# A change to a kernel

A Trainium2 kernel in Tile. Each change is traced through the code before it is run; then its result is given, and at the end why.

## The inputs

The reference program's inputs, by name, type and shape:

~~~text
x: float32 [8, 64, 64, 256]
L0_conv_w_qkv: float32 [256, 512]
L0_conv_b_qkv: float32 [512]
L0_conv_dw_kernel: float32 [3, 3, 256, 1]
L0_conv_dw_bias: float32 [256]
L0_conv_w_out: float32 [256, 256]
L0_conv_b_out: float32 [256]
L1_conv_wf: float32 [256, 32]
L1_conv_bf: float32 [32]
L1_conv_uf: float32 [1, 32]
L1_conv_wg: float32 [256, 32]
L1_conv_bg: float32 [32]
L1_conv_ug: float32 [1, 32]
L1_conv_wh: float32 [256, 32]
L1_conv_bh: float32 [32]
L1_conv_uh: float32 [1, 32]
L1_conv_wv: float32 [32, 256]
L1_conv_bv: float32 [256]
L1_conv_uv: float32 [1, 256]
L1_conv_gamma: float32 [1]
~~~

## The kernel

This version passes the check below. Parts that the changes do not touch are left out, as marked.

~~~python
from collections import defaultdict, deque
from contextlib import ExitStack
from functools import cache, partial
from types import SimpleNamespace
import concourse.bass as bass
import concourse.tile as tile
from concourse import mybir
from concourse._compat import with_exitstack
from concourse.masks import make_identity
F32 = mybir.dt.float32
I32 = mybir.dt.int32
AF = mybir.ActivationFunctionType
ALU = mybir.AluOpType
AX = mybir.AxisListType
P = 128
C = 256
H = W = 64
N = H * W
TB = 512
NB = N // TB
D = 32
NQ = P // D
L2_EPS = 1e-12
SUM_MAX, SUM_MIN = 1e20, 1e-20
# ... lines 25 to 34 stand in the diff
    def __init__(self, pieces, due=0, needs=(), after=(), ready=0, bank=False):
        self.pieces, self.due, self.ready = deque(pieces), due, ready
        self.needs, self.after, self.bank = list(needs), list(after), bank
        self.done, self.end, self.first = False, 0.0, None
    def begin(self):
        return max((n.end for n in self.needs), default=0.0)
    def work(self, engine):
        return sum(d for _, chain in self.pieces for e, d in chain if e == engine)
class Flow:
    def __init__(self):
        self.t = 0
        self.clock = dict(pe=0.0, act=0.0, dve=0.0)
        self.lanes = dict(pe=[], turn=[], act=[], dve=[], sp=[])
        self.open = None
        self.held = None
        self.exp_end = 0.0
    def add(self, lane, *args, **kw):
        task = Task(*args, **kw)
        task.lane = lane
        self.lanes[lane].append(task)
        return task
    def run(self, task):
        fn, chain = task.pieces.popleft()
# ... lines 58 to 84 left out
    def fill_pe(self, late):
        limit = self.exp_end + LAG - DRAIN
        begun = self.clock["pe"]
        while True:
# ... lines 89 to 92 left out
            total, rate = 0.0, 0.0
# ... lines 94 to 97 left out
            for k in sorted(tasks, key=lambda k: (k is not self.open, k.due)):
                chain = dict(k.pieces[0][1])
# ... lines 100 to 119 left out
    def fill_dve(self):
        until = self.clock["pe"]
        while self.clock["dve"] < until:
            now = self.clock["dve"]
            tasks = self.waiting("dve")
            ready = [k for k in tasks if k.begin() <= now + 0.05]
# ... lines 126 to 132 left out
    def step(self, scores, values):
# ... lines 134 to 142 left out
        for task in sorted(self.waiting("turn"), key=lambda k: k.due):
# ... lines 144 to 148 left out
        self.held = values
# ... lines 150 to 154 left out
        for task in self.waiting("sp"):
# ... lines 156 to 161 left out
def part_of(n, terms):
    w = TB // HALVES
    return n % terms, slice(n // terms * w, (n // terms + 1) * w)
def product(nc, out, lhsT, rhs, start=True, stop=True):
    for r in range(lhsT.shape[1] // D):
        nc.tensor.matmul(out[quad(r), :], lhsT=lhsT[:, quad(r)], rhs=rhs, start=start, stop=stop)
# ... lines 168 to 186 left out
):
    nc = tc.nc
    B = xT.shape[0]
    PSUM = bass.MemoryType.PSUM
    const = ctx.enter_context(tc.tile_pool(name="const", bufs=1))
    ps_mm = ctx.enter_context(tc.tile_pool(name="ps_mm", bufs=2, space=PSUM))
    def mm_tile(name):
        return ps_mm.tile([P, TB], F32, tag="mm", name=name)
    ident = const.tile([P, P], F32, name="ident")
    make_identity(nc, ident)
    ones = const.tile([P, P], F32, name="ones")
    nc.gpsimd.memset(ones, 1.0)
    wqkv_sb = const.tile([P, 2, 2 * C], F32, name="wqkv_sb")
    nc.sync.dma_start(out=wqkv_sb, in_=w_qkv.rearrange("(k p) m -> p k m", p=P))
    bqkv_sb = const.tile([P, 4], F32, name="bqkv_sb")
    nc.sync.dma_start(out=bqkv_sb, in_=b_qkv)
    dw_sb = const.tile([P, 2, 9], F32, name="dw_sb")
    nc.scalar.dma_start(out=dw_sb, in_=dw)
    nc.vector.tensor_scalar_mul(dw_sb, dw_sb, 1.0 / 6.0)
    dwb_sb = const.tile([P, 2], F32, name="dwb_sb")
    nc.scalar.dma_start(out=dwb_sb, in_=dw_bias)
    wout_sb = const.tile([P, 2, C], F32, name="wout_sb")
# ... lines 209 to 216 stand in the diff
        prep = prep_ctx.enter_context(tc.tile_pool(name="prep", bufs=2))
        def rows(ap, n, name):
            t = prep.tile([P, n], F32, name=name, bufs=1)
            nc.scalar.dma_start(out=t, in_=ap.to_broadcast([P, n]))
            return t
        u_r = [rows(ufgh[z], D, f"u_r{z}") for z in range(3)]
        uv_r = rows(uv, C, "uv_r")
        gam = rows(gamma, 1, "gam")
        raw = prep.tile([P, 2, 3, D], F32, name="raw", bufs=1)
        for z in range(3):
            nc.scalar.dma_start(
                out=raw[:, :, z, :], in_=wfgh[z].rearrange("(k p) m -> p k m", p=P)
            )
        bout_c = prep.tile([P, 2], F32, name="bout_c", bufs=1)
# ... lines 231 to 237 stand in the diff
            nc.scalar.dma_start(out=wv_raw[quad(r), :], in_=wv)
        def rsqrt_of(total, name):
            t = prep.tile([P, 1], F32, tag="sn_t", name=f"{name}_t")
            nc.vector.tensor_scalar_max(t, total, L2_EPS)
            nc.scalar.activation(t, t, AF.Sqrt)
            r = prep.tile([P, 1], F32, tag="sn_r", name=f"{name}_r")
            nc.vector.reciprocal(r, t)
            return r
        def inv_sigma(name, w3, u_r, kp):
            kc, n = len(w3), w3[0].shape[1]
            prod = prep.tile([P, C], F32, tag="sn_p", name=f"{name}_p")
            pv = prod[:kp, : kc * n].rearrange("p (k n) -> p k n", k=kc)
            for k in range(kc):
                nc.vector.tensor_mul(pv[:, k, :], w3[k], u_r[:kp, :])
            a = prep.tile([P, 2], F32, tag="sn_a", name=f"{name}_a")
            nc.vector.tensor_reduce(a[:kp, :kc], pv, AX.X, ALU.add)
            a2 = prep.tile([P, 2], F32, tag="sn_a2", name=f"{name}_a2")
            nc.vector.tensor_mul(a2[:kp, :kc], a[:kp, :kc], a[:kp, :kc])
            pa = mm_tile(f"{name}_pa")
            nc.tensor.matmul(
                pa[:, :kc], lhsT=ones[:kp, :], rhs=a2[:kp, :kc], start=True, stop=True
            )
            ss = prep.tile([P, 1], F32, tag="sn_s", name=f"{name}_s")
            nc.vector.tensor_reduce(ss, pa[:, :kc], AX.X, ALU.add)
            ra = rsqrt_of(ss, f"{name}_a")
            va = prep.tile([P, 2], F32, tag="sn_v", name=f"{name}_v")
            nc.vector.tensor_scalar_mul(va[:kp, :kc], a[:kp, :kc], ra[:kp])
            vb = prep.tile([P, 2, P], F32, tag="sn_vb", name=f"{name}_vb")
            for k in range(kc):
                nc.vector.tensor_scalar_mul(vb[:kp, k, :], ones[:kp, :], va[:kp, k : k + 1])
            pb = mm_tile(f"{name}_pb")
            for k in range(kc):
                nc.tensor.matmul(
                    pb[:, :n], lhsT=vb[:kp, k, :], rhs=w3[k], start=(k == 0), stop=(k == kc - 1)
                )
            bs = prep.tile([P, C], F32, tag="sn_b", name=f"{name}_b")
            nc.vector.tensor_copy(bs[:, :n], pb[:, :n])
            nc.vector.tensor_mul(prod[:, :n], bs[:, :n], bs[:, :n])
            nc.vector.tensor_reduce(ss, prod[:, :n], AX.X, ALU.add)
            rb = rsqrt_of(ss, f"{name}_b")
            nc.vector.tensor_scalar_mul(prod[:, :n], bs[:, :n], rb)
            nc.vector.tensor_mul(prod[:, :n], prod[:, :n], bs[:, :n])
            sg = prep.tile([P, 1], F32, tag="sn_g", name=f"{name}_g")
            nc.vector.tensor_reduce(sg, prod[:, :n], AX.X, ALU.add)
            inv = prep.tile([P, 1], F32, tag="sn_i", name=f"{name}_i")
            nc.vector.reciprocal(inv, sg)
            return inv
        for z in range(3):
            inv = inv_sigma("fgh"[z], [raw[:, k, z, :] for k in range(2)], u_r[z], P)
            nc.vector.tensor_scalar_mul(raw[:, :, z, :], raw[:, :, z, :], inv)
        fgh = raw.rearrange("p k z d -> p k (z d)")
        woutT = prep.tile([P, 2, C], F32, name="woutT", bufs=1)
        for k in range(2):
            pt = mm_tile(f"wt_{k}")
            for m in range(2):
                nc.tensor.transpose(
                    pt[:, m * P : (m + 1) * P], wout_sb[:, m, k * P : (k + 1) * P], ident
                )
            nc.vector.tensor_copy(woutT[:, k, :], pt[:, :C])
        for m in range(2):
            pw = mm_tile(f"wc_{m}")
            for k in range(2):
                nc.tensor.matmul(
                    pw[:, : 3 * D],
                    lhsT=woutT[:, k, m * P : (m + 1) * P],
                    rhs=fgh[:, k, :],
                    start=(k == 0),
                    stop=(k == 1),
# ... lines 306 to 326 stand in the diff
        pools = ExitStack()
        sfx = "e" if exact else ""
        out_bufs = 1 if exact else 2
        state = pools.enter_context(tc.tile_pool(name=f"state{sfx}", bufs=1))
        xpool = pools.enter_context(tc.tile_pool(name=f"xpool{sfx}", bufs=2))
        work = pools.enter_context(tc.tile_pool(name=f"work{sfx}", bufs=2))
        dram = pools.enter_context(
            tc.tile_pool(name=f"dram{sfx}", bufs=2, space=bass.MemoryType.DRAM)
        )
        ptp = pools.enter_context(tc.tile_pool(name=f"ptp{sfx}", bufs=3))
        ps_sc = pools.enter_context(tc.tile_pool(name=f"ps_sc{sfx}", bufs=1, space=PSUM))
        ps_av = pools.enter_context(tc.tile_pool(name=f"ps_av{sfx}", bufs=1, space=PSUM))
# ... lines 339 to 345 stand in the diff
        def sc_tile(name):
            return all_scores
        def weights_of(sc, name, scale):
            pt = ptp.tile([P, NQ, TB], F32, tag="pt", name=name)
            nc.scalar.activation(pt, sc, AF.Exp, scale=scale)
            return pt
        def reciprocals(pz, rt, name):
            zt = work.tile([P, TB], F32, tag="zt", name=f"zt_{name}", bufs=1)
            nc.vector.transpose(zt, pz)
            z = zt.rearrange("p (b j) -> p b j", j=D)[:, :, 0]
            nc.vector.reciprocal(rt, z)
            rr = work.tile([P, TB], F32, tag="rr", name=f"rr_{name}", bufs=1)
            nc.vector.transpose(
                rr.rearrange("p (b j) -> p b j", j=D),
                rt.unsqueeze(2).to_broadcast([P, TB // D, D]),
            )
            return rr
        def negated_rows(negm, name):
            pm = mm_tile(f"pm_{name}")
            for r in range(NQ):
                for c in range(4):
                    nc.tensor.matmul(
                        pm[r * D : r * D + 1, c * P : (c + 1) * P],
                        lhsT=negm[:, c, r : r + 1],
                        rhs=ident,
                        start=True,
                        stop=True,
                    )
            nm = work.tile([P, TB], F32, tag="nm", name=f"nm_{name}", bufs=1)
            for r in range(NQ):
                row = slice(r * D, r * D + 1)
                nc.vector.tensor_copy(nm[row, :], pm[row, :])
            return nm
        def image(b):
# ... lines 380 to 386 stand in the diff
            def load(i):
                xt[i] = xpool.tile([P, 2, TB], F32, tag="x", name=f"x_{b}_{i}")
                nc.sync.dma_start(out=xt[i], in_=load_x(b, i))
            def project(i, m, n):
                if n == 0:
                    part[i, m] = mm_tile(f"pq_{b}_{i}_{m}")
                pq = part[i, m]
                k, cols = part_of(n, 2)
                product(
                    nc, pq[:, cols], wqkv_sb[:, k, m * P : (m + 1) * P], xt[i][:, k, cols],
                    k == 0, k == 1,
                )
                if n < 2 * HALVES - 1:
                    return
                bias = bqkv_sb[:, m : m + 1]
                if m == 0:
                    qh[i] = work.tile([P, TB], F32, tag="qh", name=f"qh_{b}_{i}")
                    nc.scalar.activation(qh[i], pq, AF.Identity, bias=bias)
                elif m == 1:
                    for wq in range(2):
                        nc.scalar.activation(
# ... lines 408 to 414 left out
                            bias=bias,
# ... lines 416 to 419 left out
                else:
                    kn[i] = work.tile([P, TB], F32, tag="kn", name=f"kn_{b}_{i}", bufs=1)
                    nc.scalar.activation(kn[i], pq, AF.Identity, bias=bias)
                    nc.scalar.activation(
# ... lines 424 to 426 left out
                        bias=bias,
                    )
            def swish(i, half):
# ... lines 430 to 432 left out
                v = state.tile(
                    [P, 10, W + 2], F32, tag=f"hv{half}", name=f"hv_{b}_{i}_{half}",
                    bufs=HV[half],
# ... lines 436 to 465 left out
            def values(kind, i):
                k = sources(kind, i)[1]
                pt = mm_tile(f"pv_{b}_{kind}_{i}")
                for c in range(4):
                    cols = slice(c * P, (c + 1) * P)
                    product(nc, pt[:, cols], k[:, cols], ident)
                vs[kind, i] = work.tile([P, 4, P], F32, tag="vs", name=f"vs_{b}_{kind}_{i}")
                nc.scalar.copy(vs[kind, i], pt.rearrange("p (c d) -> p c d", c=4))
            def window_unit(kind, i):
                nm = f"{b}_{'hv'[kind]}{i}"
                u = {}
                def maxima():
                    q, k = sources(kind, i)
                    negm = work.tile([P, 4, NQ], F32, tag="negm", name=f"negm_{nm}")
                    for c in range(4):
                        sc = sc_tile(f"sm_{nm}_{c}")
                        for r in range(NQ):
                            nc.tensor.matmul(
                                sc[:, r, :], lhsT=q[quad(r), c * P : (c + 1) * P],
                                rhs=k[quad(r), :], start=True, stop=True,
                            )
                        nc.vector.tensor_reduce(negm[:, c, :], sc, AX.X, ALU.max, negate=True)
                    u["nm"] = negated_rows(negm, nm)
                def scores(c):
# ... lines 490 to 492 left out
                    sc = sc_tile(f"s_{nm}_{c}")
# ... lines 494 to 505 left out
                def weighted(c):
                    if c == 0:
                        u["num"] = ps_av.tile([P, TB], F32, tag="num", name=f"num_{nm}")
# ... lines 509 to 513 left out
                def add():
                    u["acc"] = work.tile([P, NQ, TB], F32, tag="acc", name=f"acc_{nm}", bufs=1)
                    nc.vector.tensor_add(u["acc"], u.pop(0), u.pop(1))
                def sums(z):
                    if z == "acc":
                        u["sum"] = ps_av.tile([P, TB], F32, tag="sum", name=f"sum_{nm}")
# ... lines 520 to 525 left out
                def release():
                    u["num_sb"] = work.tile(
                        [P, TB], F32, tag="nums" if kind else "ctxh", name=f"nums_{nm}"
                    )
                    nc.scalar.copy(u["num_sb"], u["num"])
                def norm():
                    num = u["num_sb"]
                    rr = reciprocals(u["sum"], recs()[:, kind * NB + i, :], nm)
                    nc.vector.tensor_mul(num, num, rr)
                    u["ctx"] = num
                    if kind:
                        u["ctx"] = work.tile([P, NQ, P], F32, tag="shuf", name=f"shuf_{nm}")
                        via = dram.tile([P, NQ, P], F32, tag="via", name=f"via_{nm}")
                        nc.sync.dma_start(out=via, in_=num.rearrange("p (j c) -> p j c", j=4))
                        for j in range(4):
                            nc.sync.dma_start(
                                out=u["ctx"][quad(j), :, :],
                                in_=via.rearrange("(r d) j c -> d j r c", d=D)[:, j],
# ... lines 544 to 629 stand in the diff
                        maxima()
# ... lines 631 to 638 stand in the diff
                            nc.tensor.matmul(
                                sc[:, r, :], lhsT=ones[row, :], rhs=u["nm"][row, :],
                                start=False, stop=True,
                            )
                    u[c] = weights_of(sc, f"p_{nm}_{c}", 1.0)
                def weighted(c):
                    if c == 0:
# ... lines 646 to 653 stand in the diff
                        u["acc"] = work.tile([P, NQ, TB], F32, tag="acc", name=f"acc_{nm}", bufs=1)
                        nc.vector.tensor_add(u["acc"], u.pop(0), u.pop(1))
                    else:
                        nc.vector.tensor_add(u["acc"], u["acc"], u.pop(c))
# ... lines 658 to 702 stand in the diff
        units, t = [], 0
        def place(u, kind):
            nonlocal t
            u.t, u.kind = t, kind
            units.append(u)
            t += u.steps
        place(ims[0].h[0], "h")
        for n, im in enumerate(ims):
            for u in im.h[1:]:
                place(u, "h")
            for u in im.v:
                place(u, "v")
            if n + 1 < len(ims):
                place(ims[n + 1].h[0], "h")
            elif exact:
                place(
                    SimpleNamespace(steps=12, scores=lambda c: None, weighted=lambda c: None), ""
                )
# ... lines 721 to 727 stand in the diff
            task = Task([])
            task.done, task.step = True, t
            weights[t] = task
            return task
        weights = {}
        for u in units:
            if not u.kind:
                continue
            e = u.t + u.steps
# ... lines 737 to 743 stand in the diff
                    )
                    if c == 1:
                        in_turn("acc", task)
# ... lines 747 to 760 stand in the diff
                )
                in_turn("acc", acc)
                sums = []
                for z, need, due in (("acc", acc, 4), (2, w[2], 5), (3, w[3], 6)):
                    sums.append(
                        flow.add(
                            "pe", [(partial(u.sums, z), [("pe", PROD)])], u.t + due,
                            [need], sums[-1:], ready=u.t + due - 1,
                        )
                    )
                in_turn("sum", sums[0])
                last_users["acc"].append(sums[0])
                for c, task in ((0, acc), (1, acc), (2, sums[1]), (3, sums[2])):
                    readers[u.t + c].append(task)
                total = sums[2]
            u.released = flow.add("act", [(u.release, [("act", COPY)])], e, ready=e)
            shuffle = [("dma", SHUFFLE)] if u.kind == "v" else []
# ... lines 778 to 795 left out
        def product_pieces(f, n, *end):
            pieces = [(partial(f, k), [("pe", PROD / HALVES)]) for k in range(n * HALVES)]
            pieces[-1] = (pieces[-1][0], [("pe", PROD / HALVES), *end])
            return pieces
        for n, im in enumerate(ims):
            last = ims[n - 1] if n else None
            h, v, l = im.h, im.v, im.l
            near, far, sw, cv, pv = {}, {}, {}, {}, {}
            im.near, im.far = near, far
            for i in range(NB):
                u = h[i]
                after = [sw[i - 2, 0], pv[0, i - 2]] if i > 1 else []
                ready = h[i - 1].t if i else max(0, u.t - 4)
                for m in (0, 2):
                    near[i, m] = flow.add(
                        "pe", product_pieces(partial(im.project, i, m), 2, ("act", EVICT)),
                        u.t - 1, [], after, ready, True,
                    )
                pv[0, i] = flow.add(
                    "pe", [(partial(im.values, 0, i), [("pe", PROD), ("act", COPY)])], u.t,
                    [near[i, 2]], [], max(0, u.t - 3), True,
# ... lines 817 to 830 stand in the diff
                        [cv[i - HV[half], half]] if i >= HV[half] else [],
                    )
                    for k in [i - 1] * (i > 0) + [i] * (i == NB - 1):
                        due = (h[k].t if not half else v[k].t) + 8
                        tap = flow.add(
                            "act", [(partial(im.conv, k, half, (0,)), [("act", EVICT)])],
                            due - 5, [sw[k, half], sw[i, half]],
                            last.results[k] if last else [],
                        )
                        taps = [
                            (partial(im.conv, k, half, (q,)), [("dve", TAP)]) for q in range(1, 9)
                        ]
                        cv[k, half] = flow.add("dve", taps, due, [tap])
            for i in range(NB):
                pv[1, i] = flow.add(
                    "pe", [(partial(im.values, 1, i), [("pe", PROD), ("act", COPY)])], v[i].t,
                    [far[k, 3] for k in range(NB)], [], v[i].t - 3, True,
                )
            context = {}
            for kind, us in enumerate((h, v)):
                for i, u in enumerate(us):
                    context[kind, i] = flow.add(
# ... lines 853 to 889 stand in the diff
            if u.kind == "v":
                two_behind("shuf", u.normed, *u.shuffled)
        for n, im in enumerate(ims):
            for i in range(1 if n else 0, NB):
                more = [] if n else [im.far[i, 1], im.far[i, 3]]
                load(im, i, im.near[i, 0], im.near[i, 2], *more)
            if n + 1 < len(ims):
                nxt = ims[n + 1]
                load(nxt, 0, nxt.near[0, 0], nxt.near[0, 2])
                for i in range(NB):
                    load(nxt, i, nxt.far[i, 1], nxt.far[i, 3])
        def unit_scores(u, c):
            if u.kind:
                flow.require(*u.ahead.get(c, ()), *readers.pop(u.t + c - 3, ()))
            u.scores(c)
            if u.kind:
# ... lines 906 to 912 left out
        with tc.manual_schedule():
            last = None
            for u in units:
                for c in range(u.steps):
                    flow.step(partial(unit_scores, u, c), partial(unit_values, u, c, last))
                last = u
            flow.drain()
# ... lines 920 to 922 left out
    attention(
# ... lines 924 to 926 left out
        exact=False,
    )
    check = ctx.enter_context(tc.tile_pool(name="check", bufs=1))
# ... lines 930 to 936 left out
    total = check.tile([1, 1], F32, name="total")
# ... lines 938 to 941 left out
    with tc.If(fine < 2 * P):
        with tc.For_i(0, B) as b:
            attention(
# ... lines 945 to 948 left out
                lambda b, m: out[bass.ds(b * C + m * P, P), :],
                exact=True,
            )
def kernel(**inputs):
    import numpy as np
    import concourse.bacc as bacc
    from concourse.bass_utils import run_bass_kernel_spmd
    a = {k.split("_", 2)[-1] if k != "x" else k: np.asarray(v) for k, v in inputs.items()}
    B = a["x"].shape[0]
    def columns(v, n):
        return v.reshape(n, P).T
    laid = {
        "xT": a["x"].reshape(B, N, C).transpose(0, 2, 1),
        "w_qkv": a["w_qkv"],
        "b_qkv": columns(a["b_qkv"], 4),
        "dw": a["dw_kernel"].reshape(9, 2, P).transpose(2, 1, 0),
        "dw_bias": columns(a["dw_bias"], 2),
# ... lines 966 to 972 stand in the diff
        "uv": a["uv"],
        "gamma": a["gamma"].reshape(1, 1),
    }
    nc = bacc.Bacc("TRN2", target_bir_lowering=False, num_devices=1)
    arrays, args = {}, []
    for name, v in laid.items():
        v = np.ascontiguousarray(v)
        arrays[f"in_{name}"] = v
        args.append(
            nc.dram_tensor(f"in_{name}", v.shape, mybir.dt.from_np(v.dtype), kind="ExternalInput").ap()
        )
    args.append(nc.dram_tensor("out_0", (B * C, N), F32, kind="ExternalOutput").ap())
# ... lines 985 to 987 left out
    out = np.asarray(r.results[0]["out_0"]).reshape(B, C, N)
    return np.ascontiguousarray(out.transpose(0, 2, 1)).reshape(B, H, W, C)
~~~

## The check

Each version is built for the chip and then run in the instruction-level simulator with its race detector on. The run must end, and the outputs must be finite and agree with the reference within bounds. A version can fail by a data race, a semaphore race, a deadlock, NaN or inf, wrong values, a read of memory that it has not written, or a refusal by the build. The simulator fills memory that was never written with NaN and refuses most reads of bytes that still belong to an earlier tile. Tile gives a tile its slot at its first write; tiles of one tag take their slots in the order in which the code first writes them, while other ready work may be reordered; a deadlock over slots is found when the kernel is built.

## Change 1, to the kernel above

~~~diff
--- before.py
+++ after.py
@@ -25,10 +25,10 @@
 def quad(r):
     return slice(r * D, (r + 1) * D)
 HALVES = 2
-HV = (3, 6)
-SCORES, VALUES, PROD, TURN, DRAIN = 0.96, 0.88, 0.86, 0.4, 0.11
+HV = (3, 5)
+SCORES, VALUES, PROD, TURN, DRAIN = 0.96, 0.88, 0.86, 0.65, 0.11
 EXP, EVICT, COPY, VIEW = 1.8, 0.62, 0.52, 0.42
-ADD, FOLD, NORM, SWISH, TAP, CONTEXT = 2.36, 1.9, 2.5, 1.15, 0.77, 1.85
+ADD, NORM, SWISH, TAP, CONTEXT = 2.36, 2.5, 1.15, 0.77, 1.85
 PE_LAG, LAG = 0.28, 0.1
 SHUFFLE, LOAD, HALO = 8.0, 4.5, 2.6
 class Task:
@@ -209,8 +209,9 @@
     nc.scalar.dma_start(out=wout_sb, in_=w_out.rearrange("(k p) m -> p k m", p=P))
     nc.vector.tensor_scalar_mul(wout_sb, wout_sb, 1.0 / 6.0)
     wcomb = const.tile([P, 2, 3 * D], F32, name="wcomb")
-    bcomb = const.tile([3 * D, 1], F32, name="bcomb")
-    wv_sb = const.tile([P, C], F32, name="wv_sb")
+    bcomb = const.tile([P, 2], F32, name="bcomb")
+    wv_sb = const.tile([P, NQ, C], F32, name="wv_sb")
+    nc.gpsimd.memset(wv_sb, 0.0)
     bias_o = const.tile([P, 2], F32, name="bias_o")
     def second_layer_weights():
         prep_ctx = ExitStack()
@@ -231,7 +232,7 @@
         nc.scalar.dma_start(out=bout_c, in_=b_out)
         bv_c = prep.tile([P, 2], F32, name="bv_c", bufs=1)
         nc.scalar.dma_start(out=bv_c, in_=bv)
-        b_raw = prep.tile([3 * D, 1], F32, name="b_raw", bufs=1)
+        b_raw = prep.tile([P, 2], F32, name="b_raw", bufs=1)
         nc.scalar.dma_start(out=b_raw, in_=bfgh)
         wv_raw = prep.tile([P, C], F32, name="wv_raw", bufs=1)
         for r in range(NQ):
@@ -306,21 +307,27 @@
                 )
             nc.vector.tensor_copy(wcomb[:, m, :], pw[:, : 3 * D])
         pb = mm_tile("bc")
-        for k in range(2):
-            nc.tensor.matmul(
-                pb[: 3 * D, 0:1],
-                lhsT=fgh[:, k, :],
-                rhs=bout_c[:, k : k + 1],
-                start=(k == 0),
-                stop=(k == 1),
+        for z, names in enumerate(((0, 1, 0, 1), (2, 2, 2, 2))):
+            for r, name in enumerate(names):
+                for k in range(2):
+                    nc.tensor.matmul(
+                        pb[quad(r), z : z + 1],
+                        lhsT=fgh[:, k, quad(name)],
+                        rhs=bout_c[:, k : k + 1],
+                        start=(k == 0),
+                        stop=(k == 1),
+                    )
+        nc.vector.tensor_add(bcomb, pb[:, 0:2], b_raw)
+        inv = inv_sigma("v", [wv_raw[:D, :]], uv_r, D)
+        for r in range(NQ):
+            nc.vector.tensor_scalar(
+                wv_sb[quad(r), r, :], wv_raw[quad(r), :], inv[quad(r)], gam[quad(r)],
+                ALU.mult, ALU.mult,
             )
-        nc.vector.tensor_add(bcomb, pb[: 3 * D, 0:1], b_raw)
-        inv = inv_sigma("v", [wv_raw[:D, :]], uv_r, D)
-        nc.vector.tensor_scalar(wv_sb, wv_raw, inv, gam, ALU.mult, ALU.mult)
         nc.vector.scalar_tensor_tensor(bias_o, bv_c, gam, bout_c, ALU.mult, ALU.add)
         prep_ctx.close()
     second_layer_weights()
-    seen = [const.tile([P, 3 * NB, TB // D], F32, name=f"seen{i}") for i in range(2)]
+    seen = [const.tile([P, 2 * NB + 2, TB // D], F32, name=f"seen{i}") for i in range(2)]
     for t in seen:
         nc.gpsimd.memset(t, 1.0)
     def attention(images, load_x, out_rows, exact):
@@ -339,7 +346,7 @@
         qv = state.tile([P, NB, TB], F32, name="qv")
         kv = state.tile([P, NB, TB], F32, name="kv")
         act = [state.tile([P, 2, TB], F32, name=f"act{i}") for i in range(NB)]
-        f4 = state.tile([P, NB, P], F32, name="f4")
+        f4 = state.tile([P, N], F32, name="f4")
         gq = state.tile([P, 2, TB], F32, name="gq")
         h_sb = state.tile([P, N // P, D], F32, name="h_sb")
         all_scores = ps_sc.tile([P, NQ, TB], F32, name="s_all")
@@ -380,7 +387,9 @@
             hv, qh, kh, kn, xt, vs, part = {}, {}, {}, {}, {}, {}, {}
             @cache
             def recs():
-                return work.tile([P, 3 * NB, TB // D], F32, tag="recs", name=f"recs_{b}")
+                return work.tile(
+                    [P, 2 * NB + 2, TB // D], F32, tag="recs", name=f"recs_{b}", bufs=1
+                )
             def note():
                 for t, op in zip(seen, (ALU.max, ALU.min)):
                     nc.vector.tensor_tensor(t, t, recs(), op)
@@ -544,86 +553,84 @@
                             )
                 def context():
                     a = act[i][:, kind, :]
-                    t = work.tile([P, TB], F32, tag="tmp", name=f"tmp_{nm}", bufs=1)
                     if kind:
-                        def view(ap):
-                            return ap.rearrange("p (s h m) -> p h s m", s=8, h=4)
-                        nc.vector.tensor_tensor(
-                            view(t),
-                            u["ctx"].rearrange("p h (s m) -> p h s m", s=8),
-                            view(a),
-                            ALU.add,
-                        )
+                        av = a.rearrange("p (s h m) -> p h s m", s=8, h=4)
+                        ctx = u["ctx"].rearrange("p h (s m) -> p h s m", s=8)
                     else:
-                        nc.vector.tensor_add(t, u["ctx"], a)
+                        av, ctx = a, u["ctx"]
+                    nc.vector.tensor_tensor(av, ctx, av, ALU.add)
                     r = work.tile([P, TB], F32, tag="relu", name=f"ct_{nm}")
-                    nc.vector.tensor_scalar(r, t, 3.0, 0.0, ALU.add, ALU.max)
-                    nc.vector.scalar_tensor_tensor(a, r, 6.0, t, ALU.min, ALU.mult)
+                    nc.vector.tensor_scalar(r, a, 3.0, 0.0, ALU.add, ALU.max)
+                    nc.vector.scalar_tensor_tensor(a, r, 6.0, a, ALU.min, ALU.mult)
                 return SimpleNamespace(
                     steps=4, scores=scores, weighted=weighted, add=add, sums=sums,
                     release=release, norm=norm, context=context,
                 )
-            def next_layer(i):
-                st = {}
-                def project_fgh(n):
-                    if n == 0:
-                        st["pf"] = mm_tile(f"pf_{b}_{i}")
-                    pf = st["pf"]
-                    k, cols = part_of(n, 2)
-                    product(
-                        nc, pf[:, cols], wcomb[:, k, :], act[i][:, k, cols], k == 0, k == 1
-                    )
-                    if n < 2 * HALVES - 1:
-                        return
-                    t = work.tile([P, TB], F32, tag="fgh", name=f"fgh_{b}_{i}", bufs=1)
-                    st["t"] = t
-                    nc.scalar.activation(t[: 3 * D, :], pf[: 3 * D, :], AF.Identity, bias=bcomb)
+            def fgh_tile(name):
+                return work.tile([P, TB], F32, tag="fgh", name=f"{name}_{b}")
+            def project_fg(p, n):
+                if n == 0:
+                    part["fg", p] = mm_tile(f"pf_{b}_{p}")
+                pf = part["fg", p]
+                k, cols = part_of(n, 2)
+                for r in range(NQ):
+                    nc.tensor.matmul(
+                        pf[quad(r), cols],
+                        lhsT=wcomb[:, k, quad(r % 2)],
+                        rhs=act[2 * p + r // 2][:, k, cols],
+                        start=(k == 0), stop=(k == 1),
+                    )
+                if n < 2 * HALVES - 1:
+                    return
+                t = fgh_tile(f"fg{p}")
+                nc.scalar.activation(t, pf, AF.Identity, bias=bcomb[:, 0:1])
+                for i in (2 * p, 2 * p + 1):
+                    z = i % 2 * 2
                     for r in range(NQ):
-                        nc.sync.dma_start(
-                            out=f4[quad(r), i, :], in_=t[quad(0), r * P : (r + 1) * P]
-                        )
-                    nc.sync.dma_start(out=gq[quad(i % NQ), i // NQ, :], in_=t[quad(1), :])
-                def turn_h():
-                    ph = mm_tile(f"ph_{b}_{i}")
+                        nc.sync.dma_start(out=f4[quad(r), i * TB : (i + 1) * TB], in_=t[quad(z)])
+                    nc.sync.dma_start(out=gq[quad(i % NQ), i // NQ, :], in_=t[quad(z + 1)])
+            def project_h(z, n):
+                if n == 0:
+                    part["h", z] = mm_tile(f"phd_{b}_{z}")
+                pf = part["h", z]
+                k, cols = part_of(n, 2)
+                for r in range(NQ):
+                    nc.tensor.matmul(
+                        pf[quad(r), cols],
+                        lhsT=wcomb[:, k, quad(2)],
+                        rhs=act[z * NQ + r][:, k, cols],
+                        start=(k == 0), stop=(k == 1),
+                    )
+                if n == 2 * HALVES - 1:
+                    part["ht", z] = fgh_tile(f"h{z}")
+                    nc.scalar.activation(part["ht", z], pf, AF.Identity, bias=bcomb[:, 1:2])
+            def turn_h(z):
+                ph = mm_tile(f"ph_{b}_{z}")
+                for c in range(4):
+                    cols = slice(c * P, (c + 1) * P)
+                    nc.tensor.transpose(ph[:, cols], part["ht", z][:, cols], ident)
+                nc.vector.tensor_copy(
+                    h_sb[:, z * 16 : (z + 1) * 16, :].rearrange("p (r c) d -> p c r d", c=4),
+                    ph.rearrange("p (c r d) -> p c r d", c=4, d=D),
+                )
+            def global_unit(z):
+                nm = f"{b}_l{z}"
+                u = {}
+                def maxima():
+                    m = work.tile([P, 4, NQ, NB], F32, tag="max", name=f"max_{nm}", bufs=1)
                     for c in range(4):
-                        nc.tensor.transpose(
-                            ph[:, c * D : (c + 1) * D],
-                            st["t"][quad(2), c * P : (c + 1) * P],
-                            ident[quad(2), quad(2)],
-                        )
-                    nc.vector.tensor_copy(
-                        h_sb[:, i * 4 : (i + 1) * 4, :],
-                        ph[:, : 4 * D].rearrange("p (c d) -> p c d", d=D),
-                    )
-                return project_fgh, turn_h
-            def global_unit(j):
-                nm = f"{b}_l{j}"
-                u = {}
-                def queries():
-                    u["g"] = work.tile([P, TB], F32, tag="g4", name=f"g4_{nm}")
-                    for r in range(NQ):
-                        nc.sync.dma_start(
-                            out=u["g"][quad(r), :], in_=gq[quad(j % NQ), j // NQ, :]
-                        )
-                def maxima():
-                    m = work.tile([P, 4, 2, NQ], F32, tag="max", name=f"max_{nm}")
-                    for c in range(4):
-                        for z in range(2):
-                            sc = sc_tile(f"sm_{nm}_{c}_{z}")
+                        for i in range(NB):
+                            sc = sc_tile(f"sm_{nm}_{c}_{i}")
                             for r in range(NQ):
                                 nc.tensor.matmul(
                                     sc[:, r, :],
-                                    lhsT=u["g"][quad(r), c * P : (c + 1) * P],
-                                    rhs=f4[quad(r), z * 4 : (z + 1) * 4, :],
+                                    lhsT=gq[quad(r), z, c * P : (c + 1) * P],
+                                    rhs=f4[quad(r), i * TB : (i + 1) * TB],
                                     start=True, stop=True,
                                 )
-                            nc.vector.tensor_reduce(m[:, c, z, :], sc, AX.X, ALU.max)
-                    one = work.tile([P, 4], F32, tag="max1", name=f"max1_{nm}")
-                    nc.vector.tensor_reduce(
-                        one, m.rearrange("p c z r -> p c (z r)"), AX.X, ALU.max, negate=True
-                    )
+                            nc.vector.tensor_reduce(m[:, c, :, i], sc, AX.X, ALU.max)
                     negm = work.tile([P, 4, NQ], F32, tag="negm", name=f"negm_{nm}")
-                    nc.vector.tensor_copy(negm, one.unsqueeze(2).to_broadcast([P, 4, NQ]))
+                    nc.vector.tensor_reduce(negm, m, AX.X, ALU.max, negate=True)
                     u["nm"] = negated_rows(negm, nm)
                 def scores(c):
                     if exact and c == 0:
@@ -631,8 +638,8 @@
                     sc = sc_tile(f"s_{nm}_{c}")
                     for r in range(NQ):
                         nc.tensor.matmul(
-                            sc[:, r, :], lhsT=f4[quad(r), c, :], rhs=u["g"][quad(r), :],
-                            start=True, stop=not exact,
+                            sc[:, r, :], lhsT=f4[quad(r), c * P : (c + 1) * P],
+                            rhs=gq[quad(r), z, :], start=True, stop=not exact,
                         )
                         if exact:
                             row = slice(r * D, r * D + 1)
@@ -646,8 +653,8 @@
                         u["num"] = ps_av.tile([P, TB], F32, tag="num", name=f"num_{nm}")
                     for r in range(NQ):
                         nc.tensor.matmul(
-                            u["num"][quad(r), :], lhsT=h_sb[:, c * 4 + r, :], rhs=u[c][:, r, :],
-                            start=(c == 0), stop=(c == NB - 1),
+                            u["num"][quad(r), :], lhsT=h_sb[:, c, :], rhs=u[c][:, r, :],
+                            start=(c == 0), stop=(c == 4 * NB - 1),
                         )
                 def add(c):
                     if c == 1:
@@ -658,45 +665,46 @@
                 def release():
                     u["num_sb"] = work.tile([P, TB], F32, tag="nums", name=f"nums_{nm}")
                     nc.scalar.copy(u["num_sb"], u["num"])
-                def fold():
-                    acc = u.pop("acc")
-                    nc.vector.tensor_add(acc[:, 0:2, :], acc[:, 0:2, :], acc[:, 2:4, :])
-                    u["total"] = work.tile([P, TB], F32, tag="total", name=f"total_{nm}", bufs=1)
-                    nc.vector.tensor_add(u["total"], acc[:, 0, :], acc[:, 1, :])
                 def sums():
                     u["sum"] = ps_av.tile([P, TB], F32, tag="sum", name=f"sum_{nm}")
-                    product(nc, u["sum"], ones, u["total"])
+                    for r in range(NQ):
+                        nc.tensor.matmul(
+                            u["sum"][quad(r), :], lhsT=ones[:, :D], rhs=u["acc"][:, r, :],
+                            start=True, stop=True,
+                        )
                 def norm():
-                    rr = reciprocals(u["sum"], recs()[:, 2 * NB + j, :], nm)
+                    rr = reciprocals(u["sum"], recs()[:, 2 * NB + z, :], nm)
                     nc.vector.tensor_mul(u["num_sb"], u["num_sb"], rr)
-                    if j == NB - 1 and not exact:
+                    if z and not exact:
                         note()
-                def result(m, n):
+                def result(r, m, n):
+                    j = z * NQ + r
                     if n == 0:
-                        u["po"] = mm_tile(f"po_{nm}_{m}")
-                    po = u["po"]
+                        part["o", j, m] = mm_tile(f"po_{nm}_{r}_{m}")
+                    po = part["o", j, m]
                     rows = slice(m * P, (m + 1) * P)
                     k, cols = part_of(n, 3)
                     product(
                         nc,
                         po[:, cols],
-                        wv_sb[:, rows] if k == 2 else wout_sb[:, k, rows],
+                        wv_sb[:, r, rows] if k == 2 else wout_sb[:, k, rows],
                         u["num_sb"][:, cols] if k == 2 else act[j][:, k, cols],
                         k == 0,
                         k == 2,
                     )
                     if n == 3 * HALVES - 1:
-                        ot = work.tile([P, TB], F32, tag="ot", name=f"ot_{nm}_{m}", bufs=out_bufs)
+                        ot = work.tile([P, TB], F32, tag="ot", name=f"ot_{nm}_{r}_{m}", bufs=out_bufs)
                         nc.scalar.activation(ot, po, AF.Identity, bias=bias_o[:, m : m + 1])
                         nc.sync.dma_start(out=out_rows(b, m)[:, j * TB : (j + 1) * TB], in_=ot)
                 return SimpleNamespace(
-                    steps=NB, queries=queries, scores=scores, weighted=weighted, add=add,
-                    release=release, fold=fold, sums=sums, norm=norm, result=result,
+                    steps=4 * NB, scores=scores, weighted=weighted, add=add,
+                    release=release, sums=sums, norm=norm, result=result,
                 )
             return SimpleNamespace(
                 load=load, project=project, swish=swish, conv=conv, values=values,
-                next_layer=next_layer, h=[window_unit(0, i) for i in range(NB)],
-                v=[window_unit(1, i) for i in range(NB)], l=[global_unit(j) for j in range(NB)],
+                project_fg=project_fg, project_h=project_h, turn_h=turn_h,
+                h=[window_unit(0, i) for i in range(NB)],
+                v=[window_unit(1, i) for i in range(NB)], l=[global_unit(z) for z in range(2)],
             )
         flow = Flow()
         ims = [image(b) for b in images]
@@ -721,7 +729,7 @@
             for u in im.l:
                 place(u, "l")
         readers = defaultdict(list)
-        last_users = dict(acc=[], sum=[], total=[])
+        last_users = dict(acc=[], sum=[])
         def in_turn(tag, task):
             task.after += last_users[tag][-1:]
         def weights_ready(t):
@@ -737,7 +745,7 @@
             w = [weights_ready(u.t + c) for c in range(u.steps)]
             if u.kind == "l":
                 chain = None
-                for c in range(1, NB):
+                for c in range(1, u.steps):
                     task = flow.add(
                         "dve", [(partial(u.add, c), [("dve", ADD)])], u.t + c + 1,
                         [w[c]] + ([w[0]] if c == 1 else [chain]), ready=u.t + c + 1,
@@ -747,14 +755,11 @@
                         readers[u.t].append(task)
                     readers[u.t + c].append(task)
                     chain = task
-                fold = flow.add("dve", [(u.fold, [("dve", FOLD)])], e, [chain], ready=e)
-                in_turn("total", fold)
-                last_users["acc"].append(fold)
                 total = flow.add(
-                    "pe", [(u.sums, [("pe", PROD)])], e + 2, [fold], ready=e
+                    "pe", [(u.sums, [("pe", PROD)])], e + 2, [chain], ready=e
                 )
                 in_turn("sum", total)
-                last_users["total"].append(total)
+                last_users["acc"].append(total)
             else:
                 acc = flow.add(
                     "dve", [(u.add, [("dve", ADD)])], u.t + 2, w[:2], ready=u.t + 2
@@ -817,14 +822,14 @@
                 )
                 for m in (1, 3):
                     after = [sw[i - 1, 1]] if m == 3 and i else []
-                    ready, due = (last.l[i].t, last.l[i].t + 9) if last else (0, u.t + 1)
+                    ready, due = (last.l[0].t + 8 * i, last.l[0].t + 8 * i + 9) if last else (0, u.t + 1)
                     end = (("act", 2 * (VIEW if m == 1 else EVICT)),)
                     far[i, m] = flow.add(
                         "pe", product_pieces(partial(im.project, i, m), 2, *end), due,
                         [], after, ready, True,
                     )
                 for half in range(2):
-                    due = u.t + 2 if not half else (last.l[i].t + 10) if last else u.t + 6
+                    due = u.t + 2 if not half else (last.l[0].t + 8 * i + 10) if last else u.t + 6
                     sw[i, half] = flow.add(
                         "dve", [(partial(im.swish, i, half), [("dve", SWISH), ("dma", HALO)])],
                         due, [far[i, 3] if half else near[i, 2]],
@@ -853,37 +858,51 @@
                         "dve", [(u.context, [("dve", CONTEXT)])], u.t + (12 if kind else 10),
                         [cv[i, kind], u.normed],
                     )
-            pf, turned, im.results = {}, {}, {}
-            for i in range(NB):
-                project_fgh, turn_h = im.next_layer(i)
-                pf[i] = flow.add(
-                    "pe", product_pieces(project_fgh, 2, ("act", EVICT)),
-                    min(v[i].t + 15, l[0].t + i - 2), [context[0, i], context[1, i]],
-                    [turned[i - 1]] if i else [], 0, True,
-                )
-                turned[i] = flow.add(
-                    "turn", [(turn_h, [("pe", TURN), ("dve", 0.3)])], l[0].t + i, [pf[i]]
-                )
-            for j, u in enumerate(l):
-                u.asked = flow.add(
-                    "sp", [(u.queries, [("dma", 4.0)])], l[j - 1].t + 2 if j else u.t - 4,
-                    [pf[j]], ready=l[j - 1].t + 1 if j else 0,
-                )
-                im.results[j] = [
-                    flow.add(
-                        "pe", product_pieces(partial(u.result, m), 3, ("act", EVICT)),
-                        u.t + u.steps + 9, [u.normed], [], 0, True,
-                    )
-                    for m in range(2)
-                ]
+            pf, ph, turned, im.results = {}, {}, {}, {}
+            order = []
+            for kind, k in (("f", 0), ("f", 1), ("h", 0), ("f", 2), ("f", 3), ("h", 1)):
+                after = order[-1:]
+                if kind == "f":
+                    due = l[0].t + (max(0, 8 * k - 4) if k > 1 else -2)
+                    pf[k] = flow.add(
+                        "pe", product_pieces(partial(im.project_fg, k), 2, ("act", EVICT), ("dma", 4.0)),
+                        due, [context[z, i] for z in range(2) for i in (2 * k, 2 * k + 1)],
+                        [*after, *([turned[0]] if k == 3 else [])], 0, True,
+                    )
+                    order.append(pf[k])
+                else:
+                    due = l[0].t + 16 * k - 1
+                    ph[k] = flow.add(
+                        "pe", product_pieces(partial(im.project_h, k), 2, ("act", EVICT)),
+                        due, [context[z, i] for z in range(2) for i in range(4 * k, 4 * k + 4)],
+                        after, 0, True,
+                    )
+                    order.append(ph[k])
+                    turned[k] = flow.add(
+                        "turn", [(partial(im.turn_h, k), [("pe", TURN), ("dve", TAP)])], due + 1, [ph[k]]
+                    )
+            for z, u in enumerate(l):
+                for r in range(NQ):
+                    im.results[z * NQ + r] = [
+                        flow.add(
+                            "pe", product_pieces(partial(u.result, r, m), 3, ("act", EVICT)),
+                            u.t + u.steps + 6 + (4 if z else 6) * r + 2 * m, [u.normed], [], 0, True,
+                        )
+                        for m in range(2)
+                    ]
             for i in range(NB):
                 h[i].ahead = {0: [near[i, 0], near[i, 2]]}
                 v[i].ahead = {0: [*far.values()]}
-                l[i].ahead = {c: [pf[c], turned[c]] for c in range(NB)}
-                l[i].ahead[0] = [*l[i].ahead[0], l[i].asked]
-                h[i].values, v[i].values, l[i].values = [pv[0, i]], [pv[1, i]], []
+                h[i].values, v[i].values = [pv[0, i]], [pv[1, i]]
                 h[i].used, v[i].used = [context[0, i]], [v[i].normed]
-                l[i].used, v[i].shuffled = im.results[i], [context[1, i]]
+                v[i].shuffled = [context[1, i]]
+            l[0].ahead = {0: [pf[0], pf[1], turned[0]], 16: [pf[2], turned[1]], 24: [pf[3]]}
+            l[1].ahead = {}
+            for z, u in enumerate(l):
+                u.values = []
+                u.used = [k for r in range(NQ) for k in im.results[z * NQ + r]]
+            if exact:
+                l[0].ahead = {0: [*order, *turned.values()]}
         for k, u in enumerate(units):
             if u.kind:
                 two_behind("ctxh" if u.kind == "h" else "nums", u.released, *u.used)
@@ -966,7 +985,9 @@
         "w_out": a["w_out"],
         "b_out": columns(a["b_out"], 2),
         "wfgh": np.stack([a["wf"], a["wg"], a["wh"]]),
-        "bfgh": np.concatenate([a["bf"], a["bg"], a["bh"]]).reshape(3 * D, 1),
+        "bfgh": np.stack(
+            [np.concatenate([a[k] for k in ks]) for ks in (["bf", "bg"] * 2, ["bh"] * NQ)], axis=1
+        ),
         "ufgh": np.stack([a["uf"], a["ug"], a["uh"]]),
         "wv": a["wv"],
         "bv": columns(a["bv"], 2),
~~~

### Trace

1. Hunks in order.
- Constants: `HV` (3, 6) to (3, 5), one slot fewer for tag `hv1`; model times change; `FOLD` goes.
- `bcomb` [96, 1] to [P, 2]; `wv_sb` [P, C] to [P, NQ, C], zeroed by a memset; `b_raw` [P, 2].
- `pb` of `bc`: columns 0 and 1, four quadrants; `wv_sb` is filled per quadrant.
- `seen` and `recs`: 24 rows become 18; `recs` gains `bufs=1`.
- `f4` [P, 1024] to [P, 4096].
- `context` works in place; `tmp` goes.
- `project_fg`, `project_h` and `turn_h` replace `next_layer`; tag `fgh` goes to two slots.
- `global_unit(z)`: two units of 32 steps instead of eight of 8; `g4`, `total` and `fold` go.
- Flow edges, `ahead`, `used`, due times; host `bfgh`.

2. Biases. `fgh[:, k, quad(name)]` with names (0,1,0,1), then (2,2,2,2), gives 32 columns to `pb[quad(r), z : z + 1]`. Does the second start in a quadrant spoil column 0? The Trainium skill's PSUM page says that a first matmul clears written-bits over bank × quadrant, not data, and column 0's pair is finished by then. Host: `["bf", "bg"] * 2` gives 128 rows and `["bh"] * NQ` gives 128, stacked to [128, 2]. All of `pb[:, 0:2]` is written before the add.

3. `wv_sb`: the memset covers everything, then `wv_sb[quad(r), r, :]` takes `wv_raw[quad(r), :]`, with scalars `inv[quad(r)]` and `gam[quad(r)]` on the same partitions. In `result`, `wv_sb[:, r, rows]` is nonzero only in quadrant r, which in `num_sb` holds block z*4+r. The other quadrants multiply finite values by zero. Values agree.

4. `context` in place: a = ctx + a, r = max(a+3, 0), a = min(r, 6)*a. Each instruction reads and writes its in/out elements at the same positions. Later readers see the same quantity as before.

5. `project_fg`, p=0: r=0 is f of block 0, r=1 g of block 0, r=2 f of block 1, r=3 g of block 1. The copies use z = i%2*2: block 0 from quadrants 0 and 1, block 1 from 2 and 3. For p=3, blocks 6 and 7 go to `gq[quad(2)]` and `gq[quad(3)]`, row 1. `f4[quad(r), i*512...]` gets four replicas. Step c takes keys c*128 on; c=0..15 needs pf[0] and pf[1], c=16..23 pf[2], c=24..31 pf[3]; `l[0].ahead` names these at 0, 16 and 24. `l[1]` comes later, so its empty `ahead` closes on l[0]'s steps.

6. `turn_h`: the transposed column c holds (r, d) for block z*4+r, positions c*128 on; it is stored at z*16 + r*4 + c, the 128-key index that `h_sb[:, c, :]` uses. turned[1] is required at step 16 and, through the `after` chain, follows pf[3] as well; its needs are contexts, all of earlier units, so there is no cycle. `fgh` tiles are first written in order f0, f1, h0, f2, f3, h1. f2 waits for f0's copies; f3 for h0... with two slots f3 takes f1's or h0's, and its flow edge on turned[0] places h0's reader first.

7. `global_unit`, weights: c=0 starts `num`, c=31 stops it, and each quadrant has its own group in the bank. `sums` multiplies `ones[:, :D]` by `acc[:, r, :]` into quadrant r, the full sum for that query block. `last_users["acc"].append(total)` now names the reader of `acc`, in place of the fold. Exact path: `m[:, c, :, i]` takes four values, the reduce over i gives [P, 4, NQ], and `negated_rows` puts block r's row at partition 32r, which `ones[row, :]` and `u["nm"][row, :]` use.

8. Space. `f4` adds 12288 bytes, `wv_sb` 3072, the second `fgh` slot 2048; `g4`, `tmp` and `total` give back 8192, `hv1` 2640, `recs` 1920. The net is about 4.6 KiB. Some tiles, `kh` among them, stand in lines left out, so the total cannot be formed.

9. `recs`. `return work.tile(... tag="recs", name=f"recs_{b}", bufs=1)`: one tile per image by `@cache`, now in one slot. For image 0, when is it last used? `note()` reads it inside `l[1].norm` ("if z and not exact"), and `l[0].norm` and `l[1].norm` write rows 16 and 17. When is image 1's tile first written? In `norm` of its h[0]: `reciprocals(u["sum"], recs()[:, kind * NB + i, :], nm)`, where `nc.vector.reciprocal(rt, z)` writes it.

10. Which of the two comes first? `if n + 1 < len(ims): place(ims[n + 1].h[0], "h")` stands before `for u in im.l: place(u, "l")`. So image 1's h[0] has its four steps before image 0's l[0]. Its sums read weights; `readers.pop(u.t + c - 3, ())` requires those readers before the three-slot `ptp` tag is reused, so the sums are issued within the first steps of l[0]. l[0]'s own sums need the chain of adds through c=31.

11. Could image 1's h[0] norm be put off until after image 0's l[1] norm? Both units use `u["sum"]` from `ps_av`, tag `sum`, one slot. l[0]'s `sum` tile cannot be written until h[0]'s has been read by `nc.vector.transpose(zt, pz)`. That frees `sum`, but `zt` is `bufs=1` too: l[0]'s transpose into its `zt` needs the earlier `zt` released, which needs h[0]'s `reciprocal(rt, z)` to have read it. That reciprocal is the first write to `recs_1`.

12. The cycle: `recs_1`'s first write needs `recs_0`'s slot; `recs_0` is free only after l[0].norm, l[1].norm and `note()`; l[0].norm's `zt` needs that same reciprocal done. Reordering of ready work does not help, as each link is a slot with one buffer. With two slots, as before, `recs_1` took the other one and nothing waited. The unprinted lines 778 to 795 may hold flow edges for `normed`, but an edge can only add waits or fix an order, and no order of these tiles works.

13. Does more than one image reach one `attention` call? The arguments at lines 924 to 926 are left out. `load(nxt, 0, ...)`, `last = ims[n - 1]` and `im.results` feeding the next image's taps serve several images, and the exact call takes b from `For_i(0, B)` by itself. The non-exact call almost surely takes the whole batch. Were B equal to 1, the slot would be enough.

14. Tag `nums`: l[0]'s tile lives through eight results; the next user two behind is image 1's v[0], placed after l[1], and `used` lists all eight results. `po` uses `mm` with two slots, as other projections do. No second cycle shows there.

15. Weighing. The arithmetic of the new layout holds throughout. The one-slot `recs` tag is met at build with two or more images, on every schedule, and ranks first; the space sum is an open lesser risk. The forecast is a deadlock over slots: image 1's first reciprocal waits for a tile that image 0's global units, issued behind it, still have to use.

Verdict before the run: it deadlocks (chance of passing: 10 in 100).

### Result

The version deadlocked.

~~~text
DeadlockException: Deadlock detected!
Tile recs_1_3004 (needed by I-3007, InstReciprocal from kernel.py::363) is waiting for a slot of tag 'recs' of pool 'work' (bufs=1); all of that tag's slots are held by recs_0_674.
Tile p_0_l0_5_3087 (needed by I-3088, InstActivation from kernel.py::357) is waiting for a slot of tag 'pt' of pool 'ptp' (bufs=3); all of that tag's slots are held by p_0_l0_2_2983, p_0_l0_3_3015, p_0_l0_4_3044.
Tile x_1_3_3208 (needed by I-3209, InstDMACopy from kernel.py::398) is waiting for a slot of tag 'x' of pool 'xpool' (bufs=2); all of that tag's slots are held by x_1_1_2793, x_1_2_3038.
If the tiles on a line above must be live at the same time, raise bufs= for their tag or give some of them another tag.
  line 1006, in kernel: with tile.TileContext(nc) as tc:
~~~

## Trying a fix

Steps 9 to 12 found it: I-3007 is the reciprocal, waiting for `recs_1_3004`; `recs_0_674` holds the one slot. The `pt` and `x` lines likely follow. Separate window and global tiles, each noted after its last norm, supply release in time without extra bytes.

~~~diff
--- before.py
+++ after.py
@@ -387,11 +387,12 @@
             hv, qh, kh, kn, xt, vs, part = {}, {}, {}, {}, {}, {}, {}
             @cache
-            def recs():
+            def recs(g):
                 return work.tile(
-                    [P, 2 * NB + 2, TB // D], F32, tag="recs", name=f"recs_{b}", bufs=1
-                )
-            def note():
+                    [P, 2 if g else 2 * NB, TB // D], F32, tag=f"recs{g}", name=f"recs{g}_{b}", bufs=1
+                )
+            def note(g):
+                rows = slice(2 * NB, 2 * NB + 2) if g else slice(0, 2 * NB)
                 for t, op in zip(seen, (ALU.max, ALU.min)):
-                    nc.vector.tensor_tensor(t, t, recs(), op)
+                    nc.vector.tensor_tensor(t[:, rows, :], t[:, rows, :], recs(g), op)
             def load(i):
                 xt[i] = xpool.tile([P, 2, TB], F32, tag="x", name=f"x_{b}_{i}")
@@ -540,6 +541,8 @@
                 def norm():
                     num = u["num_sb"]
-                    rr = reciprocals(u["sum"], recs()[:, kind * NB + i, :], nm)
+                    rr = reciprocals(u["sum"], recs(0)[:, kind * NB + i, :], nm)
                     nc.vector.tensor_mul(num, num, rr)
+                    if kind and i == NB - 1 and not exact:
+                        note(0)
                     u["ctx"] = num
                     if kind:
@@ -674,8 +677,8 @@
                         )
                 def norm():
-                    rr = reciprocals(u["sum"], recs()[:, 2 * NB + z, :], nm)
+                    rr = reciprocals(u["sum"], recs(1)[:, z, :], nm)
                     nc.vector.tensor_mul(u["num_sb"], u["num_sb"], rr)
                     if z and not exact:
-                        note()
+                        note(1)
                 def result(r, m, n):
                     j = z * NQ + r
~~~

Image 0's window rows are noted in `v[7].norm`; the single `sum` slot puts that norm before image 1's first reciprocal, so the window slot is free by then. The global rows wait only on `l[1]`. The two tags take 1024 and 128 bytes, the same 1152 as before. What remains open is a second slot fault, or an SBUF total or wrong value that the deadlock hid; those carry most of the doubt. Chance of passing: 72 in 100.

The patched version passed the check.

The run confirms that the deadlock is gone and that the patched SBUF layout fits; the patched version was not run on a chip. The patch cures the fault and keeps one slot per tag. The next image's window reciprocals now wait for `note(0)`, and each image in the first pass runs four note instructions instead of two. The `sum` slot by itself orders only the transpose that reads it; `note(0)` follows in the same `norm` and needs nothing from the next image, and the one `recs0` slot makes the next image's reciprocal wait for it. Two slots for `recs` in the first pass only (`bufs=out_bufs`) instead would break the same cycle, for 1152 more bytes there.

## Why change 1 failed

A tile holds its slot from its first write to its last use, so a one-slot tag needs the old tile's last use to be able to come before the next tile's first write. The rule comes from the check's text and the message. Before the change, the pool's default of two slots let one image's window units start while the previous image's reciprocals were still in use.

On a chip. The build stops while the instructions are being ordered, so no program exists and nothing reaches a chip.

The trace in hindsight. The forecast of a deadlock was right. Steps 9 to 12 decided it.

Step 6 is too loose about the `fgh` slots: if two slots go round in turn, h0 reuses f0's, f2 f1's and f3 h0's, so f2 would wait for f1's copies. The edge on `turned[0]` does cover h0's reader.

Step 13 rested on left-out call arguments. The message settles it, since tiles of images 0 and 1 meet in one schedule.

Step 8 left the space total open, and its net of about 4.6 KiB is not right: its own terms come to 4656 bytes, about 4.5 KiB, and it leaves out the two `seen` tiles, which give back 768 bytes, and the tags `max` (256 more) and `max1` (32 less), with which the net is about 4.0 KiB. The patched version keeps that net and passes.

To carry over. When a tag's `bufs` is cut to one, find for each tile the first write of the next tile in that tag, and check that the earlier tile's last use does not depend on anything that must wait for that write. A tile that lives through a whole image is a likely place for such a cycle when the code starts the next image early.
